# A change to a kernel

A Trainium2 kernel in raw Bass. Each change is traced through the code before it is run; then its result is given, and at the end why.

## The inputs

The reference program's inputs, by name, type and shape:

~~~text
x: float32 [32, 256, 256]
ctx_1024: float32 [32, 77, 256]
g_xattn: float32 [2]
g_ffn: float32 [2]
L0_xattn_Wq: float32 [256, 256]
L0_xattn_bq: float32 [256]
L0_xattn_Wkv: float32 [512, 256]
L0_xattn_bkv: float32 [512]
L0_xattn_Wo: float32 [256, 256]
L0_xattn_bo: float32 [256]
L0_ffn_w_freq_real: float32 [256, 256]
L0_ffn_w_freq_imag: float32 [256, 256]
L0_ffn_bias: float32 [256]
L1_xattn_wq: float32 [256, 256]
L1_xattn_wk: float32 [256, 256]
L1_xattn_wv: float32 [256, 256]
L1_xattn_wo: float32 [256, 256]
L1_xattn_rel_bias: float32 [32, 16]
L1_ffn_gate_w: float32 [8, 256]
L1_ffn_w_up: float32 [8, 512, 256]
L1_ffn_w_down: float32 [8, 256, 512]
L1_ffn_expert_bias: float32 [8]
~~~

## The kernel

This version passes the check below. Parts that the changes do not touch are left out, as marked.

~~~python
import math
from contextlib import ExitStack, contextmanager
import numpy as np
import concourse.bass as bass
from concourse import mybir
F32, F32R, BF16 = mybir.dt.float32, mybir.dt.float32r, mybir.dt.bfloat16
U32, I32 = mybir.dt.uint32, mybir.dt.int32
ALU, ACT, AX = mybir.AluOpType, mybir.ActivationFunctionType, mybir.AxisListType
P = 128
B, T, D = 32, 256, 256
S = 77
H, DH = 16, 16
G, HG = 2, 8
NC, NK = T // P, D // P
# ... lines 15 to 22 left out
TOK = B * T
PAIRS = B // 2
# ... lines 25 to 28 left out
ROW = D + 1
EPS = 1e-5
LINE = T + S - 1
# ... lines 32 to 39 left out
def constants():
# ... lines 41 to 49 left out
    before = p[:, None] < p[None, :]
    k = np.arange(LINE)
    hot = np.zeros((32, LINE))
    hot[buckets(S - 1 - k), k] = 1
    a = 2 * np.pi * (np.outer(np.arange(D), np.arange(D)) % D) / D
    f = np.float32
    return {
        "c_ident": ident.astype(f), "c_head_of_dim": head_of_dim.astype(f), "c_head_of_rest": head_of_rest.astype(f),
        "c_expand": expand.reshape(H, -1).astype(f), "c_before": before.astype(f), "c_hot": hot.astype(f),
# ... lines 59 to 62 left out
def build(nc, a, out):
# ... lines 64 to 71 left out
    with keep:
        sems = {}
        def sem(name):
            if name not in sems:
                sems[name] = keep.enter_context(nc.semaphore(name))
            return sems[name]
# ... lines 78 to 82 left out
        token_id = sbuf(keep, "token_id", [P, NC])
        gates = sbuf(keep, "gates", [P, 4])
        first_row = sbuf(keep, "first_row", [P, E])
        tile_table = sbuf(keep, "tile_table", [1, 2 * NT], I32)
        sb1 = lambda name, shape, dt=F32: sbuf(part1, name, shape, dt)
        w_hi = sb1("w_hi", [P, 9, NK, D], F32R)
        w_lo = sb1("w_lo", [P, 9, NK, D], F32R)
        wg_hi = sb1("wg_hi", [P, NK, E], F32R)
        wg_lo = sb1("wg_lo", [P, NK, E], F32R)
        wg_raw = sb1("wg_raw", [P, NK, E])
        head_of_dim = sb1("head_of_dim", [P, HG])
        head_of_rest = sb1("head_of_rest", [P, HG])
        expand = sb1("expand", [H, G, KEYS], F32R)
        ident_b = sb1("ident_b", [P, P], BF16)
        ident_r = sb1("ident_r", [P, P], F32R)
        before_b = sb1("before_b", [P, P], BF16)
        ones_b = sb1("ones_b", [P, P], BF16)
        iota_e = sb1("iota_e", [P, E])
        bq = sb1("bq", [P, G])
        bk = sb1("bk", [P, 2, G])
        bv_row = sb1("bv_row", [P, D])
        bo_row = sb1("bo_row", [P, D])
# ... lines 105 to 110 stand in the diff
        bias_t = sb1("bias_t", [P, NC, G, KEYS], BF16)
        x = [sb1(f"x{u}", [P, NC, D]) for u in range(2)]
        xn = [sb1(f"xn{u}", [P, NC, D]) for u in range(2)]
        x_end = sb1("x_end", [P, NC, D])
        xr = sb1("xr", [P, NC, D])
        stats = [sb1(f"stats{u}", [P, NC, 6]) for u in range(2)]
        mv = [sb1(f"mv{u}", [P, NC, 2]) for u in range(2)]
        var = [sb1(f"var{u}", [P, NC]) for u in range(2)]
        rstd = [sb1(f"rstd{u}", [P, NC]) for u in range(2)]
        t_hi = [sb1(f"t_hi{u}", [P, NK, T], F32R) for u in range(2)]
        t_lo = [sb1(f"t_lo{u}", [P, NK, T], F32R) for u in range(2)]
        q_hi = [sb1(f"q_hi{u}", [P, G, T], F32R) for u in range(2)]
        q_lo = [sb1(f"q_lo{u}", [P, G, T], F32R) for u in range(2)]
        ctx = [sb1(f"ctx{u}", [P, NK, S]) for u in range(2)]
        c_hi = sb1("c_hi", [P, NK, 2, 2 * S0 + REST], F32R)
        c_lo = sb1("c_lo", [P, NK, 2, 2 * S0 + REST], F32R)
        SP = S + 1
        k_hi = sb1("k_hi", [P, 2, G, 2, SP], F32R)
        k_lo = sb1("k_lo", [P, 2, G, 2, SP], F32R)
# ... lines 130 to 136 left out
        neg_mx = [sb1(f"neg_mx{u}", [H, T], F32R) for u in range(2)]
        pr = [sb1(f"pr{u}", [P, G, NJ, T]) for u in range(2)]
        pr_rest = [sb1(f"pr_rest{u}", [REST, G, T]) for u in range(2)]
# ... lines 140 to 142 left out
        score = sb1("score", [P, NC, E])
# ... lines 144 to 147 left out
        hot = sb1("hot", [P, 2, NC, E])
        hot_s = sb1("hot_s", [P, 2, NC, E])
        weight = [sb1(f"weight{u}", [P, 2, NC]) for u in range(2)]
# ... lines 151 to 155 left out
        routed = [sb1(f"routed{u}", [P, 2, NC, ROW]) for u in range(2)]
# ... lines 157 to 171 left out
        half_dve = sb1("half_dve", [P, 1])
        fft_in = pr[0][:].rearrange("p g j t -> p (g j t)").rearrange("p (n k d) -> p n k d", n=4, k=NK)
        w_raw = {w: pr[1][:].rearrange("p g j t -> p (g j t)").rearrange("p (n k d) -> p n k d", n=4, k=NK)[:, n]
                 for n, w in enumerate((WQ0, WK0, WO0, WV0))}
        w_raw |= {w: t[:] for w, t in ((WQ1, x[0]), (WK1, x[1]), (WO1, xn[0]), (WV1, xn[1]))}
        WEIGHTS = ((WQ0, "wq0_t"), (WK0, "wk0_t"), (WO0, "wo0_t"), (WV0, "wv0_t"),
                   (WQ1, "L1_xattn_wq"), (WK1, "L1_xattn_wk"), (WO1, "L1_xattn_wo"), (WV1, "L1_xattn_wv"))
        rflat = [r[:].rearrange("p j c d -> p (j c d)") for r in routed]
        fft_neg, fft_ut = (rflat[0][:, n * 512:(n + 1) * 512].rearrange("p (k d) -> p k d", k=NK) for n in range(2))
        fft_vt, wf_full = (rflat[1][:, n * 512:(n + 1) * 512].rearrange("p (k d) -> p k d", k=NK) for n in range(2))
        before_f = x_end[:, 0, 0:P]
        bias_f = pr[0][:].rearrange("p g j t -> p (g j) t")
        bias_rest_f = pr_rest[0][:]
        bias_t_f = pr[1][:].rearrange("p g j t -> p (g j t)").rearrange("p (c g h s) -> p c g h s", c=NC, g=G, h=HG)
        vflat = vb[:].rearrange("p l u n -> p (l u n)")
        expand_raw = vflat[0:H, 0:G * KEYS].rearrange("p (g n) -> p g n", g=G)
        hot_raw = vflat[0:32, 1280:1280 + LINE]
        line_sb = vflat[0:H, 2600:2600 + LINE]
        bias_t_rest_f = vflat[:, 2048:2048 + NC * G * REST].rearrange("p (c g h s) -> p c g h s", c=NC, g=G, h=HG)
# ... lines 191 to 197 stand in the diff
            return bass.AP(t, part0 * row + offset, [[row, parts], *dims])
        sb2 = lambda name, shape, dt=F32: sbuf(part2, name, shape, dt)
        part1.close()
        up_hi = sb2("up_hi", [P, E, NK * HID], F32R)
        up_lo = sb2("up_lo", [P, E, NK * HID], F32R)
        down_hi = sb2("down_hi", [P, E, NH * D], F32R)
        down_lo = sb2("down_lo", [P, E, NH * D], F32R)
        raw = [sb2(f"raw{i}", [P, 1024]) for i in range(4)]
        xe = [sb2(f"xe{i}", [P, ROW]) for i in range(DEEP)]
        ids = [sb2(f"ids{i}", [P, 1], U32) for i in range(DEEP)]
        xt_hi = [sb2(f"xt_hi{i}", [P, NK, P], F32R) for i in range(2)]
        xt_lo = [sb2(f"xt_lo{i}", [P, NK, P], F32R) for i in range(2)]
        relu = [sb2(f"relu{i}", [P, HID]) for i in range(2)]
        h = [sb2(f"h{i}", [P, HID]) for i in range(2)]
        ht_hi = [sb2(f"ht_hi{i}", [P, NH, P], F32R) for i in range(2)]
        ht_lo = [sb2(f"ht_lo{i}", [P, NH, P], F32R) for i in range(2)]
        y = [sb2(f"y{i}", [P, D]) for i in range(DEEP)]
        def passes(hi_a, lo_a, hi_b, lo_b):
# ... lines 216 to 220 left out
        def num(t, per, more):
            return t[0] * per + (t[1] * per + more)
        def wait(engine, name, value):
            if not isinstance(value, int) or value > 0:
                engine.wait_ge(sem(name), value)
        def half(do, a, early, slots):
            def fill(slot):
                for stage, *args in slots.get(slot, ()):
                    do[stage](*args)
# ... lines 230 to 248 left out
            fill(6)
            do["exp"](*a, 1)
            do["by_key"](*a, 2)
            do["exp"](*a, 2)
            fill(7)
            do["sums"](*a, 0, 0)
            do["sums"](*a, 0, 1)
            fill(8)
            do["sums"](*a, 1, 0)
            fill(9)
            do["sums"](*a, 1, 1)
            fill(10)
        def steps(*parts):
            return {n: [step for part in parts for step in part.get(n, ())] for n in range(1, 11)}
        def ffn_steps(u, t):
            return {1: [("turn", "a0", u, t, False)], 2: [("turn_low", "a0", u, t)], 3: [("output", 0, u, t)], 4: [("norm", 1, u, t)],
                    6: [("turn", "t1", u, t, False)], 7: [("turn_low", "t1", u, t), ("ffn", u, t)], 8: [("norm", 2, u, t)],
                    9: [("turn", "t2", u, t, False), ("turn_low", "t2", u, t)]}
        def router_steps(u, t, more):
# ... lines 268 to 283 stand in the diff
                half(do, (0, t, 0), True, steps(before, {4: [("values", 1, t)], 7: [("values_rest", 1, t)]}, spread_steps(0, 1, t), start_steps(1, t), after))
            def second_half(t, before):
                half(do, (1, t, 0), False, steps(before, ffn_steps(0, t), spread_steps(1, 0, t)))
            def third_half(t, more):
                n = (t[0], t[1] + 1)
                half(do, (0, t, 1), False, steps(ffn_steps(1, t), spread_steps(1, 1, t), {
                    5: [("split_ctx", 0, n), ("split_ctx", 1, n)], 7: [("keys", 0, n)]} if more else {}))
            def fourth_half(t, more):
                n = (t[0], t[1] + 1)
                extra = (spread_steps(0, 0, n), {3: [("keys", 1, n)], 4: [("values", 0, n)], 7: [("values_rest", 0, n)]},
                         start_steps(0, n)) if more else ()
                if more:
                    do["keys_taken"](n)
                half(do, (1, t, 1), True, steps(router_steps(0, t, more), *extra, choose_steps(0, t)))
            start = (0, 0)
            do["loads"](start)
            for u in range(2):
                do["load_x"](u, start)
            for u in range(2):
                do["split_ctx"](u, start)
            for l in range(2):
                do["keys"](l, start)
            for n in range(4):
                do["spread"](0, 0, start, n)
            do["values"](0, start)
            do["values_rest"](0, start)
            do["stats0"](0, start)
            do["norm"](0, 0, start)
            do["turn"]("t0", 0, start, False)
            do["turn_low"]("t0", 0, start)
            first_half(start, {}, {})
            second_half(start, {})
            with fori(0, PAIRS - 1) as it:
                t, n = (it, 0), (it, 1)
                do["loads"](n)
                third_half(t, True)
                do["load_x"](0, n)
                do["store_x"](0, t)
                fourth_half(t, True)
                do["load_x"](1, n)
                do["store_x"](1, t)
                first_half(n, steps(send_steps(0, t), router_steps(1, t, False)), choose_steps(1, t))
                second_half(n, send_steps(1, t))
            t = (PAIRS - 1, 0)
            third_half(t, False)
            do["store_x"](0, t)
            fourth_half(t, False)
            do["store_x"](1, t)
# ... lines 332 to 338 stand in the diff
            up(0, 0)
            x_turn(0, 1)
            h_turn(0, 0)
            up(0, 1)
            for j in range(1, DEEP):
                x_turn(0, j + 1)
                down(0, j - 1)
                h_turn(0, j)
                up(0, j + 1)
            with fori(0, NT // DEEP - 2) as k:
                for j in range(DEEP, 2 * DEEP):
                    x_turn(k, j + 1)
                    down(k, j - 1)
                    h_turn(k, j)
                    up(k, j + 1)
            k = NT // DEEP - 2
            for j in range(DEEP, 2 * DEEP):
                if j + 1 < 2 * DEEP:
                    x_turn(k, j + 1)
# ... lines 358 to 364 left out
        def _(sp):
# ... lines 366 to 394 left out
            for e in range(2):
                sp.dma_start(bias_f[e * S0:(e + 1) * S0],
                             bass.AP(line, e * LINE, [[1, S0], [2 * LINE, G * NJ], [1, T]])).then_inc(sem("tab_in"), 16)
            for hh in range(HG):
                sp.dma_start(bias_rest_f[hh * S1:(hh + 1) * S1],
                             bass.AP(line, hh * LINE + S0, [[1, S1], [HG * LINE, G], [1, T]])).then_inc(sem("tab_in"), 16)
# ... lines 401 to 403 left out
                    sp.dma_start(bias_t_f[:, c, g], bass.AP(line, start, [[1, P], [LINE, HG], [1, S0]])).then_inc(sem("tab_in"), 16)
                    sp.dma_start(bias_t_rest_f[:, c, g], bass.AP(line, start + S0, [[1, P], [LINE, HG], [1, S1]])).then_inc(sem("tab_in"), 16)
            sp.wait_ge(sem("zero_ready"), 2)
            sp.dma_start(acc[TOK:TOK + P, :], zero_rows[:, 0:D]).then_inc(sem("acc_zero"), 16)
            sp.wait_ge(sem("setup_vec"), 1)
            sp.wait_ge(sem("setup_act"), 1)
            def loads(t):
                for u in range(2):
                    wait(sp, f"c_hi_ready{u}", num(t, 1, 0))
                    wait(sp, f"c_lo_ready{u}", num(t, 1, 0))
                    sp.dma_start(ctx[u][:], a["ctx_t"][bass.ds(num(t, 2, u), 1), :, :]
                                 .rearrange("b (k p) s -> p (b k) s", p=P)).then_inc(sem(f"ctx_in{u}"), 16)
            def load_x(u, t):
                wait(sp, f"x_added{u}", num(t, 3, 0))
                sp.dma_start(x[u][:], a["x_rows"][bass.ds(num(t, 2 * T, u * T), T), :]
                             .rearrange("(c p) d -> p c d", p=P)).then_inc(sem(f"x_in{u}"), 16)
            def store_x(u, t):
                sp.wait_ge(sem(f"x_added{u}"), num(t, 3, 3))
                sp.dma_start(acc[bass.ds(num(t, 2 * T, u * T), T), :].rearrange("(c p) d -> p c d", p=P), x_end[:])\
# ... lines 423 to 428 stand in the diff
                sp.wait_ge(sem(f"x_out{u}"), PAIRS * 16)
                sp.wait_ge(sem(f"scattered{u}"), PAIRS * 64)
            sp.wait_ge(sem("table_ready"), 1)
            sp.wait_ge(sem("ended"), 16 * (E + 1))
            for n in range(2 * E):
                if n >= 4:
                    sp.wait_ge(sem("part_hi"), n - 3)
                    sp.wait_ge(sem("part_lo"), n - 3)
                name, k = (("w_up_t", NK), ("w_down_t", NH))[n % 2]
                sp.dma_start(raw[n % 4][:].rearrange("p (k n) -> p k n", k=k),
                             a[name][n // 2].rearrange("(k p) n -> p k n", p=P)).then_inc(sem(f"raw_in{n % 4}"), 16)
            def load(k, j):
                if j >= DEEP:
                    sp.wait_ge(sem("xe_used"), k * DEEP + (j - DEEP + 1))
                    sp.wait_ge(sem("ids_ready"), k * DEEP + (j - DEEP + 1))
                carrier(sp)
                row = sp.value_load(tile_table[0:1, bass.ds(k * DEEP + j, 1)], min_val=0, max_val=IDLE)
                sp.dma_start(xe[j % DEEP][:], sorted_rows[bass.ds(row, P), :]).then_inc(sem(f"xe_in{j % DEEP}"), 16)
            for j in range(DEEP):
                load(0, j)
            with sp.Fori(0, NT // DEEP - 1) as k:
                for j in range(DEEP):
                    load(k, DEEP + j)
# ... lines 452 to 457 stand in the diff
                      allow_small_or_imprecise_dtypes=True).then_inc(sem("consts"), 1)
            pool.iota(first_row[:], pattern=[[CAP, E]], base=0, channel_multiplier=0,
                      allow_small_or_imprecise_dtypes=True).then_inc(sem("consts"), 1)
            pool.iota(run[:], pattern=[[CAP, E]], base=0, channel_multiplier=0,
                      allow_small_or_imprecise_dtypes=True).then_inc(sem("consts"), 1)
            pool.iota(token_id[:], pattern=[[P, NC]], base=0, channel_multiplier=1,
                      allow_small_or_imprecise_dtypes=True).then_inc(sem("consts"), 1)
            pool.iota(tile_table[:, 0:NT], pattern=[[1, NT]], base=0, channel_multiplier=0).then_inc(sem("consts"), 1)
            pool.iota(own_row[:], pattern=[[0, 1]], base=0, channel_multiplier=1,
                      allow_small_or_imprecise_dtypes=True).then_inc(sem("consts"), 1)
            pool.memset(zero_rows[:, 0:D], 0.0).then_inc(sem("zero_ready"), 1)
            pool.iota(zero_rows[:, D:ROW], pattern=[[0, 1]], base=TOK, channel_multiplier=1,
                      allow_small_or_imprecise_dtypes=True).then_inc(sem("zero_ready"), 1)
            pool.wait_ge(sem("bias_t_ready"), 2)
            pool.wait_ge(sem("small_copied"), 5)
            pool.wait_ge(sem("line_done"), 1)
            pool.memset(vb[:], 0.0).then_inc(sem("vb_zero"), 1)
            pool.wait_ge(sem("vb_zero"), 1)
# ... lines 476 to 486 left out
            def split_ctx(u, t):
# ... lines 488 to 494 left out
                   .then_inc(sem(f"c_lo_ready{u}"), 1)
            def pow_var(s, u, t):
                pool.wait_ge(sem(f"var_ready{u}"), num(t, 4, s + 1))
                pool.tensor_tensor(rstd[u][:], var[u][:], half_power[:], ALU.pow).then_inc(sem(f"rstd_ready{u}"), 1)
            def norm(s, u, t):
                if s < 2:
                    pool.wait_ge(sem(f"xn_ready{u}"), num(t, 4, s + 1))
                    pool.tensor_tensor(x[u][:], x[u][:], (bo_row, ffn_row)[s][:, None, :].to_broadcast([P, NC, D]), ALU.add)\
                        .then_inc(sem(f"x_biased{u}"), 1)
            def spread(l, u, t, n):
                if n == 0:
                    pool.wait_ge(sem(f"k_hi_ready{l}"), num(t, 1, 1))
                    pool.wait_ge(sem(f"k_lo_ready{l}"), num(t, 1, 1))
                    wait(pool, f"sc_done{u}", num(t, 2 * (G + 1), (l - 1) * (G + 1)))
                to, k = ((kb_hi, k_hi), (kb_lo, k_lo))[n % 2]
                g = n // 2
                mask = head_of_dim[:, :, None]
                pool.tensor_tensor(to[:, l, u, g, 0:MAIN].rearrange("p (h s) -> p h s", h=HG),
                                   k[:, l, g, u, None, 0:S0].to_broadcast([P, HG, S0]), mask.to_broadcast([P, HG, S0]), ALU.mult)
# ... lines 514 to 519 stand in the diff
                pool.wait_ge(sem(f"id_ready{u}"), num(t, 1, 1))
                carrier(pool)
                for j in range(2):
                    for c in range(NC):
# ... lines 524 to 534 stand in the diff
            for e in range(E + 1):
                pool.indirect_dma_start(out=sorted_rows, out_offset=bass.IndirectOffsetOnAxis(ap=ends[:, e:e + 1], axis=0),
                                        in_=zero_rows[:], in_offset=None).then_inc(sem("ended"), 16)
            pool.wait_ge(sem("acc_zero"), 16)
            for u in range(2):
                pool.wait_ge(sem(f"x_out{u}"), 16 * PAIRS)
            with pool.Fori(0, NT // DEEP) as k:
                for j in range(DEEP):
                    pool.wait_ge(sem("y_ready"), k * DEEP + (j + 1))
                    pool.wait_ge(sem("ids_ready"), k * DEEP + (j + 1))
                    pool.wait_ge(sem("added"), k * (DEEP * 16) + j * 16)
                    carrier(pool)
                    pool.indirect_dma_start(out=acc, out_offset=bass.IndirectOffsetOnAxis(ap=ids[j][:], axis=0),
                                            in_=y[j][:], in_offset=None, compute_op=ALU.add).then_inc(sem("added"), 16)
            pool.wait_ge(sem("added"), NT * 16)
        @block.scalar
        def _(act):
            act.wait_ge(sem("small_in"), SMALL)
            act.activation(gates[:], gates[:], ACT.Tanh).then_inc(sem("gates_ready"), 1)
# ... lines 554 to 572 left out
            def split_ctx(u, t):
                act.wait_ge(sem(f"ctx_in{u}"), num(t, 16, 16))
                if u == 0:
                    wait(act, "v_done1", num(t, 2, 0))
# ... lines 577 to 580 left out
            def keys(l, t):
                act.wait_ge(sem(f"k_done{l}"), num(t, 1, 1))
                for u in range(2):
                    wait(act, f"kb_ready{l}{u}", num(t, 4, 0))
# ... lines 585 to 591 left out
            def queries(u, t, l):
                act.wait_ge(sem(f"q_done{u}"), num(t, 2, l + 1))
                for g in range(G):
                    act.activation(q_hi[u][:, g], bankA[:, g * T:(g + 1) * T], ACT.Identity,
                                   bias=bq[:, g:g + 1] if l == 0 else bk[:, 1, g:g + 1]).then_inc(sem(f"q_hi_ready{u}"), 1)
            def turn_max(u, t, l):
                act.wait_ge(sem(f"mt_done{u}"), num(t, 2, l + 1))
                act.activation(neg_mx[u][:], sc[0:H, 0, 0:T], ACT.Copy, scale=-1.0).then_inc(sem(f"neg_mx_ready{u}"), 1)
            def exp(u, t, l, g):
                scale = DH ** -0.5 if l == 0 else 1.0
                if g == 0:
                    wait(act, f"pvc_done{u}", num(t, 2 * NC, l * NC))
# ... lines 604 to 610 left out
            def choose(u, t):
# ... lines 612 to 614 left out
            def weigh(u, t):
                act.wait_ge(sem(f"weight_ready{u}"), num(t, 1, 1))
                wait(act, f"scattered{u}", num(t, 64, 0))
                for j in range(2):
                    for c in range(NC):
                        last = act.activation(routed[u][:, j, c, 0:D], xr[:, c, :], ACT.Copy, scale=weight[u][:, j, c:c + 1])
                last.then_inc(sem(f"routed_ready{u}"), 1)
            part1_order({"split_ctx": split_ctx, "keys": keys, "turn": turn, "queries": queries, "turn_max": turn_max,
                         "exp": exp, "choose": choose, "weigh": weigh}, act.Fori)
# ... lines 624 to 642 left out
        def _(dve):
            links = [0]
            def link(ins, t=(0, 0)):
                links[0] += 1
                ins.then_inc(sem("dve_link"), 1)
                dve.wait_ge(sem("dve_link"), links[0] if isinstance(t[0], int) else t[0] * LINKS + links[0])
            dve.wait_ge(sem("fft_in"), 64)
            dve.tensor_scalar(fft_neg, fft_in[:, 3], -1.0, None, ALU.mult).then_inc(sem("fft_uv_out"), 1)
# ... lines 651 to 656 left out
            link(dve.tensor_scalar(wf_gate[:], gates[:, 2:3], 1.0 / D, None, ALU.mult))
            link(dve.tensor_scalar(bo_row[:], bo_row[:], gates[:, 0:1], None, ALU.mult))
            link(dve.tensor_scalar(ffn_row[:], ffn_row[:], gates[:, 2:3], None, ALU.mult))
            dve.wait_ge(sem("w_in"), 16 * len(WEIGHTS))
            for n, (w, _name) in enumerate(WEIGHTS):
                dve.wait_ge(sem("w_hi_ready"), n + 1)
                scale = gates[:, WO.index(w):WO.index(w) + 1] if w in WO else 1.0
                last = dve.scalar_tensor_tensor(out=w_lo[:, w], in0=w_raw[w], scalar=scale, in1=w_hi[:, w],
                                                op0=ALU.mult, op1=ALU.subtract)
            last.then_inc(sem("w_split"), 1)
            dve.wait_ge(sem("small_copied"), 5)
            dve.tensor_tensor(wg_lo[:], wg_raw[:], wg_hi[:], ALU.subtract).then_inc(sem("w_split"), 1)
            dve.wait_ge(sem("fft_done"), 1)
            dve.tensor_scalar(wf_full, sc[:, 4, :].rearrange("p (k n) -> p k n", k=NK), wf_gate[:, 0:1], None, ALU.mult)\
                .then_inc(sem("wf_sum"), 1)
            dve.wait_ge(sem("wf_sum"), 1)
            dve.wait_ge(sem("w_hi_ready"), len(WEIGHTS) + 1)
            dve.tensor_tensor(w_lo[:, WF], wf_full, w_hi[:, WF], ALU.subtract).then_inc(sem("w_split"), 1)
            dve.wait_ge(sem("bias_hi_ready"), 2)
            dve.tensor_tensor(bias_lo[:, :, 0:NJ, :], bias_f[:].rearrange("p (g j) t -> p g j t", g=G), bias_hi[:, :, 0:NJ, :], ALU.subtract)
# ... lines 677 to 683 stand in the diff
                dve.wait_ge(sem(f"k_hi_ready{l}"), num(t, 1, 1))
                for g in range(G):
                    last = dve.scalar_tensor_tensor(
                        out=k_lo[:, l, g].rearrange("p u s -> p (u s)"), in0=(bankA, bankC)[l][:, g * 2 * SP:(g + 1) * 2 * SP],
                        scalar=bk[:, l, g:g + 1], in1=k_hi[:, l, g].rearrange("p u s -> p (u s)"), op0=ALU.add, op1=ALU.subtract)
                last.then_inc(sem(f"k_lo_ready{l}"), 1)
            def stats_of(s, u, t):
                rows = x_end if s == 3 else x[u]
                if s == 0:
                    dve.wait_ge(sem(f"x_in{u}"), num(t, 16, 16))
                for c in range(NC):
                    last = dve.bn_stats(stats[u][:, c], rows[:, c])
                link(last, t)
                carrier(dve)
                for c in range(NC):
                    last = dve.bn_aggr(mv[u][:, c], stats[u][:, c])
                link(last, t)
                dve.tensor_scalar(var[u][:], mv[u][:, :, 1], EPS, None, ALU.add).then_inc(sem(f"var_ready{u}"), 1)
            def norm(s, u, t):
                dve.wait_ge(sem(f"rstd_ready{u}"), num(t, 4, s + 1))
                if s == 3:
                    wait(dve, f"routed_ready{1 - u}", num(t, 1, u))
                rows, to = (x_end, xr) if s == 3 else (x[u], xn[u])
                for c in range(NC):
                    last = dve.tensor_scalar(to[:, c], rows[:, c], mv[u][:, c, 0:1], rstd[u][:, c:c + 1], ALU.subtract, ALU.mult)
# ... lines 709 to 713 left out
            def add_x(s, u, t):
# ... lines 715 to 717 left out
                else:
                    wait(dve, f"x_out{1 - u}", num(t, 16, 16 * u))
                dve.tensor_tensor((x_end if s == 2 else x[u])[:].rearrange("p c d -> p (c d)"), x[u][:].rearrange("p c d -> p (c d)"),
                                  bankB[:], ALU.add).then_inc(sem(f"x_added{u}"), 1)
                dve.wait_ge(sem(f"x_added{u}"), num(t, 3, s + 1))
                stats_of(s + 1, u, t)
            def values(u, t):
                dve.wait_ge(sem(f"v_done{u}"), num(t, 2, 1))
                for l in range(2):
                    for e in range(2):
# ... lines 728 to 730 left out
                        if l == 0:
                            last = dve.tensor_tensor(dst, src, view(bv_row, e * DH, pat, e * S0, S0), ALU.add)
# ... lines 733 to 735 left out
            def values_rest(u, t):
                dve.wait_ge(sem(f"v_done{u}"), num(t, 2, 2))
                wait(dve, f"v_ready{1 - u}", num(t, 2, 2 * u))
                link(dve.tensor_tensor(v_tmp[:], bankA[0:REST, 0:D], bv_row[0:REST, :], ALU.add), t)
                for g in range(G):
                    mask = head_of_rest[0:REST, :, None].to_broadcast([REST, HG, DH])
                    dve.tensor_tensor(vr[:, 0, u, g, :, 0:DH], v_tmp[:, g * P:(g + 1) * P].rearrange("p (h d) -> p h d", h=HG), mask, ALU.mult)
                    last = dve.tensor_tensor(vr[:, 1, u, g, :, 0:DH], bankA[0:REST, D + g * P:D + (g + 1) * P].rearrange("p (h d) -> p h d", h=HG), mask, ALU.mult)
                last.then_inc(sem(f"v_ready{u}"), 1)
            def queries_low(u, t, l, g):
                dve.wait_ge(sem(f"q_hi_ready{u}"), num(t, 2 * G, l * G + G))
                dve.scalar_tensor_tensor(
                    out=q_lo[u][:, g], in0=bankA[:, g * T:(g + 1) * T], scalar=bq[:, g:g + 1] if l == 0 else bk[:, 1, g:g + 1],
                    in1=q_hi[u][:, g], op0=ALU.add, op1=ALU.subtract).then_inc(sem(f"q_lo_ready{u}"), 1)
            def by_token(u, t, l, n):
                dve.wait_ge(sem(f"m_done{u}"), num(t, 10, l * 5 + n + 1))
                if n < NC * G:
                    b = TOKEN_BANKS[n]
                    c, g = b // G, b % G
                    dve.tensor_reduce(mx[u][:, c, g * HG:(g + 1) * HG], sc[:, b, :].rearrange("p (h s) -> p h s", h=HG),
                                      AX.X, ALU.max).then_inc(sem(f"m_read{u}"), 1)
                else:
                    dve.tensor_reduce(mx_rest[:].rearrange("p c h -> p (c h)"), sc[:, 4, 0:NC * G * REST].rearrange("p (h s) -> p h s", s=S1),
                                      AX.X, ALU.max).then_inc(sem(f"m_read{u}"), 1)
            def join_max(u, t, l):
                dve.wait_ge(sem(f"m_read{u}"), num(t, 10, l * 5 + 5))
                dve.tensor_tensor(mx[u][:], mx[u][:], mx_rest[:], ALU.max).then_inc(sem(f"mx_ready{u}"), 1)
            def sums(u, t, l, c, g):
                if g == 0:
                    return
                o = sc[:, c, 0:H * VW].rearrange("p (h v) -> p h v", v=VW)
                dve.wait_ge(sem(f"pvc_done{u}"), num(t, 2 * NC, l * NC + c + 1))
                link(dve.reciprocal(rden[:, c], o[:, :, DH]), t)
                dve.tensor_tensor(xn[u][:, c].rearrange("p (h d) -> p h d", d=DH), o[:, :, 0:DH],
                                  rden[:, c, :, None].to_broadcast([P, H, DH]), ALU.mult).then_inc(sem(f"attn_ready{u}"), 1)
# ... lines 771 to 776 stand in the diff
                for c in range(NC):
                    last = dve.max(top[:, c], biased[:, c])
                link(last, t)
                carrier(dve)
# ... lines 781 to 787 stand in the diff
                                             top_f[:, :, j:j + 1].to_broadcast([P, NC, E]), ALU.is_equal)
# ... lines 789 to 804 stand in the diff
                link(dve.tensor_tensor(place_e[:], ranks[:, 0:NC * E].rearrange("p (c e) -> p c e", c=NC),
                                       run[:, None, :].to_broadcast([P, NC, E]), ALU.add), t)
                link(dve.tensor_tensor(place_e[:, 1], ranks[:, NC * E:NC * E + E], place_e[:, 1], ALU.add), t)
                for c in range(NC):
                    link(dve.tensor_tensor(run[:], ranks[:, (NC + c) * E:(NC + c + 1) * E], run[:], ALU.add), t)
                for j in range(2):
# ... lines 811 to 816 stand in the diff
                before = links[0]
                with dve.Fori(start, end) as it:
                    yield it
                    assert links[0] - before == LINKS, links[0] - before
                links[0] = before + (end - start) * LINKS
            part1_order({
# ... lines 823 to 829 stand in the diff
            after(dve.tensor_scalar(ends_f[:, 0:E], run[:], own_row[:, 0:1], None, ALU.add))
            after(dve.tensor_scalar(ends_f[:, E:E + 1], own_row[:], float(IDLE), None, ALU.add))
            dve.tensor_copy(ends[:], ends_f[:]).then_inc(sem("ends_ready"), 1)
            after(dve.tensor_tensor(count[:], run[:], first_row[:], ALU.subtract))
            after(dve.tensor_scalar(count_i[:], count[:], float(P - 1), None, ALU.add))
            after(dve.tensor_scalar(tiles_i[:], count_i[:], P.bit_length() - 1, None, ALU.arith_shift_right))
            after(dve.tensor_copy(tiles_f[:], tiles_i[:]))
            after(dve.tensor_copy(until[:, 0:1], tiles_f[:, 0:1]))
            for e in range(1, E):
                after(dve.tensor_tensor(until[:, e:e + 1], until[:, e - 1:e], tiles_f[:, e:e + 1], ALU.add))
            after(dve.scalar_tensor_tensor(out=shift[:, 1:E], in0=until[:, 0:E - 1], scalar=float(-P), in1=first_row[:, 1:E],
                                           op0=ALU.mult, op1=ALU.add))
            after(dve.tensor_copy(step_of[:, 0:1], shift[:, 1:2]))
            after(dve.tensor_tensor(step_of[:, 1:E - 1], shift[:, 2:E], shift[:, 1:E - 1], ALU.subtract))
            after(dve.tensor_scalar(rows_f[:], tile_no[:], float(P), None, ALU.mult))
            after(dve.tensor_scalar(expert_f[:], tile_no[:], until[0:1, 0:1], None, ALU.is_ge))
            for e in range(1, E):
                after(dve.tensor_scalar(past[:], tile_no[:], until[0:1, e - 1:e], None, ALU.is_ge))
                after(dve.scalar_tensor_tensor(out=rows_f[:], in0=past[:], scalar=step_of[0:1, e - 1:e], in1=rows_f[:],
                                               op0=ALU.mult, op1=ALU.add))
                if e > 1:
                    after(dve.tensor_tensor(expert_f[:], expert_f[:], past[:], ALU.add))
            after(dve.tensor_scalar(past[:], tile_no[:], until[0:1, E - 1:E], None, ALU.is_lt))
            after(dve.tensor_scalar(rows_f[:], rows_f[:], float(-IDLE), None, ALU.add))
            after(dve.tensor_tensor(rows_f[:], rows_f[:], past[:], ALU.mult))
            after(dve.tensor_scalar(rows_f[:], rows_f[:], float(IDLE), None, ALU.add))
# ... lines 856 to 869 left out
            def up_part(k, j):
                dve.wait_ge(sem("relu_ready"), k * DEEP + (j + 1))
                dve.scalar_tensor_tensor(out=h[j % 2][:], in0=sc[:, 2 + j % 2, :], scalar=0.0, in1=relu[j % 2][:], op0=ALU.max, op1=ALU.mult)\
# ... lines 873 to 879 left out
        def _(pe):
# ... lines 881 to 899 left out
            def keys(l, t):
# ... lines 901 to 903 left out
                if l == 0:
                    wait(pe, "q_lo_ready0", num(t, 2 * G, 0))
# ... lines 906 to 913 left out
            def values(u, t):
                if u == 0:
                    wait(pe, "q_lo_ready1", num(t, 2 * G, 0))
# ... lines 917 to 925 left out
            def turn(name, u, t, more):
# ... lines 927 to 935 left out
                for k in range(NK):
                    for c in range(NC):
                        last = pe.transpose(bankC[:, k * T + c * P:k * T + (c + 1) * P], rows[:, c, k * P:(k + 1) * P], ident[:])
# ... lines 939 to 949 left out
            def output(l, u, t):
                if (u, l) == (0, 0):
                    wait(pe, "place_ready1", num(t, 1, 0))
                if (u, l) == (1, 1):
                    pe.wait_ge(sem("place_ready0"), num(t, 1, 1))
                rows_by(f"a{l}", u, WO[l], t)
            def ffn(u, t):
                rows_by("t1", u, WF, t)
            def queries(u, t, l):
# ... lines 959 to 961 left out
                for g in range(G):
                    part = slice(g * P, (g + 1) * P)
                    last = product(bankA[:, g * T:(g + 1) * T],
                                   [(w[:, WQ[l], k, part], m[:, k]) for k in range(NK) for w, m in passes(w_hi, w_lo, t_hi[u], t_lo[u])])
                last.then_inc(sem(f"q_done{u}"), 1)
            def by_token(u, t, l, n):
# ... lines 968 to 971 left out
                if n in (1, 3):
                    wait(pe, f"attn_ready{1 - u}", num(t, 2 * NC, (l + u) * NC - (n == 1)))
# ... lines 974 to 986 left out
            def by_key(u, t, l, g):
# ... lines 988 to 991 left out
                for gg, j in [(g, j) for j in range(NJ)] if g < G else [(n, NJ) for n in range(G)]:
                    rows = P if j < NJ else REST
                    dst = sc[:, 2 * gg + j // 2, (j % 2) * T:(j % 2 + 1) * T] if j < NJ else sc[0:REST, 4, gg * T:(gg + 1) * T]
# ... lines 995 to 1011 left out
            def gate(u, t):
# ... lines 1013 to 1018 left out
            def places(u, t):
                pe.wait_ge(sem(f"hot_ready{u}"), num(t, 1, 1))
# ... lines 1021 to 1026 left out
            part1_order({
                "keys": keys, "keys_taken": keys_taken, "values": values, "values_rest": values_rest, "turn": turn, "output": output, "ffn": ffn,
                "queries": queries, "by_token": by_token, "turn_max": turn_max, "by_key": by_key, "sums": sums, "gate": gate,
                "places": places,
# ... lines 1031 to 1065 left out
def kernel(**inputs):
# ... lines 1067 to 1071 left out
    arrays["wq0_t"] = arrays.pop("L0_xattn_Wq").T
    arrays["wk0_t"] = kv[:D].T
    arrays["wv0_t"] = kv[D:].T
    arrays["wo0_t"] = arrays.pop("L0_xattn_Wo").T
    arrays["w_gate_t"] = arrays.pop("L1_ffn_gate_w").T
# ... lines 1077 to 1086 left out
    return result[:TOK].reshape(B, T, D)
~~~

## The check

Each version is built for the chip and then run in the instruction-level simulator with its race detector on. The run must end, and the outputs must be finite and agree with the reference within bounds. A version can fail by a data race, a semaphore race, a deadlock, NaN or inf, wrong values, a read of memory that it has not written, or a refusal by the build. The simulator fills memory that was never written with NaN and refuses most reads of bytes that still belong to an earlier tile. The race detector takes semaphore waits and drains, with what follows from them, as order. Queue order serves between TensorE's matmuls and transposes, except in the row-tile case below; on another engine it does not order a compute instruction's write after an earlier compute instruction's read, whatever the distance. It also counts as data races, when nothing orders them, two engines on one PSUM bank and 32-partition quadrant, reads included; two matmuls from different row tiles of one tiling mode into one bank and quadrant; and two Pool instructions in which different Q7 cores both read or both write the same 16 partitions, the cores being counted from each operand's start partition. A wait on an engine's compute instruction covers its earlier compute instructions. Most reads of SBUF or PSUM bytes last written under another tensor's name are refused, padding included.

## Change 1, to the kernel above

~~~diff
--- before.py
+++ after.py
@@ -105,6 +105,7 @@
         ffn_row = sb1("ffn_row", [P, D])
         eb_row = sb1("eb_row", [P, E])
         table = sb1("table", [32, H])
+        rows_each = sb1("rows_each", [P, NC])
         half_power = sb1("half_power", [P, NC])
         bias_hi = sb1("bias_hi", [P, G, NJ + 1, T], F32R)
         bias_lo = sb1("bias_lo", [P, G, NJ + 1, T], F32R)
@@ -191,7 +192,7 @@
         bank_ht = (sc[:, 4], bankC[:])
         SMALL = 16 * 16
         TABLES = 16 * (2 + HG + 4 * NC)
-        LINKS = 56
+        LINKS = 52
         TOKEN_BANKS = (2, 0, 3, 1)
         def view(t, offset, dims, part0=0, parts=P):
             row = t[:].ap[0][0]
@@ -268,16 +269,16 @@
             return {1: [("turn", "a1", u, t, False)], 2: [("turn_low", "a1", u, t)], 3: [("output", 1, u, t)], 4: [("norm", 3, u, t)],
                     6: [("turn", "t3", u, t, more)], 7: [("turn_low", "t3", u, t)], 8: [("gate", u, t), ("choose", u, t)]}
         def choose_steps(u, t):
-            return {10: [("weights", u, t)]}
+            return {9: [("columns", u, t)], 10: [("places", u, t), ("weights", u, t)]}
         def send_steps(u, t):
-            return {1: [("places", u, t)], 3: [("weigh", u, t)], 5: [("send", u, t)]}
+            return {2: [("weigh", u, t)], 3: [("send", u, t)]}
         def start_steps(u, t):
             return {5: [("stats0", u, t)], 7: [("norm", 0, u, t)], 8: [("turn", "t0", u, t, False)], 9: [("turn_low", "t0", u, t)]}
         def spread_steps(l, u, t):
             return {4: [("spread", l, u, t, 0)], 6: [("spread", l, u, t, 1)], 8: [("spread", l, u, t, 2), ("spread", l, u, t, 3)]}
         def part1_order(do, fori):
             every = ("queries", "by_token", "join_max", "queries_low", "turn_max", "by_key", "exp", "sums", "turn", "turn_low", "output",
-                     "norm", "ffn", "gate", "choose", "weights", "places", "stats0", "spread", "weigh", "send", "split_ctx", "keys", "values",
+                     "norm", "ffn", "gate", "choose", "columns", "weights", "places", "stats0", "spread", "weigh", "send", "split_ctx", "keys", "values",
                      "values_rest", "keys_taken", "loads", "load_x", "store_x")
             do = {name: do.get(name, lambda *args: None) for name in every}
             def first_half(t, before, after):
@@ -332,7 +333,7 @@
             for slot in steps(send_steps(0, t), router_steps(1, t, False), choose_steps(1, t)).values():
                 for stage, *args in slot:
                     do[stage](*args)
-            for stage in ("places", "weigh", "send"):
+            for stage in ("weigh", "send"):
                 do[stage](1, t)
         def in_order(fori, up, x_turn, down, h_turn):
             x_turn(0, 0)
@@ -423,6 +424,7 @@
                   .then_inc(sem(f"x_out{u}"), 16)
             part1_order({"loads": loads, "load_x": load_x, "store_x": store_x}, sp.Fori)
             sp.wait_ge(sem("ranks_done1"), PAIRS)
+            sp.wait_ge(sem("id_next"), 2 * PAIRS)
             sp.wait_ge(sem("place_ready1"), PAIRS)
             for u in range(2):
                 sp.wait_ge(sem(f"routed_ready{u}"), PAIRS)
@@ -452,6 +454,7 @@
         @block.gpsimd
         def _(pool):
             pool.memset(half_power[:], -0.5).then_inc(sem("consts"), 1)
+            pool.memset(rows_each[:], float(T)).then_inc(sem("consts"), 1)
             pool.memset(bk[:, 1, :], 0.0).then_inc(sem("consts"), 1)
             pool.memset(ones_b[:], 1.0).then_inc(sem("consts"), 1)
             pool.iota(iota_e[:], pattern=[[1, E]], base=0, channel_multiplier=0,
@@ -514,6 +517,26 @@
                 pool.tensor_tensor(to[:, l, u, g, MAIN:KEYS].rearrange("p (h s) -> p h s", h=HG),
                                    k[:, l, g, u, None, S0:S].to_broadcast([P, HG, S1]), mask.to_broadcast([P, HG, S1]), ALU.mult)\
                     .then_inc(sem(f"kb_ready{l}{u}"), 1)
+            def weights(u, t):
+                pool.wait_ge(sem(f"hot_ready{u}"), num(t, 1, 1))
+                wait(pool, f"routed_ready{u}", num(t, 1, 0))
+                wait(pool, f"scattered{u}", num(t, 64, 0))
+                for j in range(2):
+                    last = pool.tensor_tensor(hot_s[:, j], hot[:, j], score[:], ALU.mult)
+                last.then_inc(sem(f"halved{u}"), 1)
+                step = 1
+                for width in (4, 2):
+                    pool.wait_ge(sem(f"halved{u}"), num(t, 3, step))
+                    pool.tensor_tensor(hot_s[:, :, :, 0:width], hot_s[:, :, :, 0:width], hot_s[:, :, :, width:2 * width], ALU.add)\
+                        .then_inc(sem(f"halved{u}"), 1)
+                    step += 1
+                pool.wait_ge(sem(f"halved{u}"), num(t, 3, 3))
+                pool.tensor_tensor(weight[u][:], hot_s[:, :, :, 0], hot_s[:, :, :, 1], ALU.add).then_inc(sem(f"weight_ready{u}"), 1)
+                for j in range(2):
+                    last = pool.tensor_copy(routed[u][:, j, :, D], token_id[:])
+                last.then_inc(sem(f"id_ready{u}"), 1)
+                pool.wait_ge(sem(f"id_ready{u}"), num(t, 1, 1))
+                pool.tensor_tensor(token_id[:], token_id[:], rows_each[:], ALU.add).then_inc(sem("id_next"), 1)
             def send(u, t):
                 pool.wait_ge(sem(f"place_ready{u}"), num(t, 1, 1))
                 pool.wait_ge(sem(f"routed_ready{u}"), num(t, 1, 1))
@@ -524,11 +547,11 @@
                         pool.indirect_dma_start(
                             out=sorted_rows, out_offset=bass.IndirectOffsetOnAxis(ap=place[u][:, j, c:c + 1], axis=0),
                             in_=routed[u][:, j, c, :], in_offset=None).then_inc(sem(f"scattered{u}"), 16)
-            pool.wait_ge(sem("consts"), 9)
+            pool.wait_ge(sem("consts"), 10)
             pool.wait_ge(sem("setup_vec"), 1)
             part1_order({
                 "split_ctx": split_ctx, "stats0": lambda u, t: pow_var(0, u, t), "output": lambda l, u, t: pow_var(2 * l + 1, u, t),
-                "ffn": lambda u, t: pow_var(2, u, t), "norm": norm, "spread": spread, "send": send,
+                "ffn": lambda u, t: pow_var(2, u, t), "norm": norm, "spread": spread, "weights": weights, "send": send,
             }, pool.Fori)
             pool.wait_ge(sem("ends_ready"), 1)
             pool.wait_ge(sem("zero_ready"), 2)
@@ -677,7 +700,7 @@
             dve.tensor_tensor(bias_lo[0:REST, :, NJ, :], bias_rest_f, bias_hi[0:REST, :, NJ, :], ALU.subtract).then_inc(sem("bias_lo_ready"), 1)
             dve.wait_ge(sem("bias_t_ready"), 2)
             dve.wait_ge(sem("bias_lo_ready"), 1)
-            dve.wait_ge(sem("consts"), 9)
+            dve.wait_ge(sem("consts"), 10)
             dve.tensor_copy(half_dve[:], gates[:, 0:1]).then_inc(sem("setup_vec"), 1)
             dve.wait_ge(sem("v_ones"), 16)
             def keys(l, t):
@@ -771,6 +794,7 @@
             def choose(u, t):
                 dve.wait_ge(sem(f"es_ready{u}"), num(t, 1, 1))
                 link(dve.tensor_scalar(e1[:], es[u][:], 1.0, None, ALU.add), t)
+                wait(dve, f"weight_ready{1 - u}", num(t, 1, u))
                 link(dve.reciprocal(score[:], e1[:]), t)
                 link(dve.tensor_tensor(biased[:], score[:], eb_row[:, None, :].to_broadcast([P, NC, E]), ALU.add), t)
                 carrier(dve)
@@ -781,7 +805,7 @@
                 for c in range(NC):
                     last = dve.max_index(top_i[:, c], top[:, c], biased[:, c])
                 link(last, t)
-            def weights(u, t):
+            def columns(u, t):
                 link(dve.tensor_copy(top_f[:], top_i[:, :, 0:2]), t)
                 for j in range(2):
                     last = dve.tensor_tensor(hot[:, j], iota_e[:, None, :].to_broadcast([P, NC, E]),
@@ -789,16 +813,6 @@
                 link(last, t)
                 wait(dve, f"ranks_done{1 - u}", num(t, 1, u))
                 dve.tensor_tensor(hot_sum[:], hot[:, 0], hot[:, 1], ALU.add).then_inc(sem(f"hot_ready{u}"), 1)
-                for j in range(2):
-                    last = dve.tensor_tensor(hot_s[:, j], hot[:, j], score[:], ALU.mult)
-                link(last, t)
-                wait(dve, f"routed_ready{u}", num(t, 1, 0))
-                wait(dve, f"scattered{u}", num(t, 64, 0))
-                dve.tensor_reduce(weight[u][:], hot_s[:], AX.X, ALU.add).then_inc(sem(f"weight_ready{u}"), 1)
-                for j in range(2):
-                    last = dve.tensor_copy(routed[u][:, j, :, D], token_id[:])
-                last.then_inc(sem(f"id_ready{u}"), 1)
-                link(dve.tensor_scalar(token_id[:], token_id[:], float(T), None, ALU.add), t)
             def places(u, t):
                 dve.wait_ge(sem(f"ranks_done{u}"), num(t, 1, 1))
                 ranks = bankB
@@ -811,6 +825,7 @@
                     last = dve.tensor_tensor(hot_p[:, j], hot[:, j], place_e[:], ALU.mult)
                 link(last, t)
                 link(dve.tensor_reduce(place_f[:], hot_p[:], AX.X, ALU.add), t)
+                wait(dve, f"scattered{u}", num(t, 64, 0))
                 dve.tensor_copy(place[u][:], place_f[:]).then_inc(sem(f"place_ready{u}"), 1)
             @contextmanager
             def loop(start, end):
@@ -823,7 +838,7 @@
                 "keys": keys, "stats0": lambda u, t: stats_of(0, u, t), "norm": norm, "turn_low": turn_low,
                 "output": lambda l, u, t: add_x(2 * l, u, t), "ffn": lambda u, t: add_x(1, u, t), "values": values,
                 "values_rest": values_rest, "queries_low": queries_low, "by_token": by_token, "join_max": join_max, "sums": sums,
-                "choose": choose, "weights": weights, "places": places,
+                "choose": choose, "columns": columns, "places": places,
             }, loop)
             after = link
             after(dve.tensor_copy(tile_no[:], tile_table[:, 0:NT]))
~~~

### Trace

1. The hunks in order.
 - New `rows_each` [P, NC], part 1, 8 bytes a partition.
 - `LINKS` goes from 56 to 52.
 - `choose_steps`: slot 9 `columns`, slot 10 `places` then `weights`. `send_steps`: `weigh` in slot 2, `send` in slot 3. `every` gains `columns`.
 - The tail drops `places` for u=1.
 - SP waits for `id_next` >= 2*PAIRS.
 - Pool gets a memset of `rows_each` with one more `consts` increment; both printed waits become 10.
 - Pool gets `weights`: `hot_s`, `hot`, `score`, `weight[u]`, `routed[u][..., D]`, `token_id`, semaphores `halved{u}`, `weight_ready{u}`, `id_ready{u}`, `id_next`.
 - DVE `choose` waits for `weight_ready{1-u}`; `weights` shrinks to `columns`; `places` waits for `scattered{u}`; the stage table is updated.

2. LINKS. Per user, the old `weights` held four `link` calls: the `top_f` copy, the `hot` pair, the `hot_s` pair, and the `token_id` update. `columns` keeps the first two. Two users per trip lose 4, so 56 - 4 = 52. A trip still holds `choose`, `columns` and `places` once for u=0 (fourth half) and once for u=1 (first half of n). The assertion in `loop` holds, and `t[0] * LINKS + links[0]` stays consistent because t and n both carry `it`.

3. `consts`. The increments are half_power, rows_each, bk, ones_b, iota_e, first_row, run, token_id, tile_table and own_row: 10. Pool and DVE wait for 10. Whether a left-out line waits for a smaller count is not printed. `rows_each` and `token_id` are written before their first read by the Pool wait for 10.

4. Pool halving. E must be 8 for widths 4, 2 and a final 0+1. `dve.max` over an `[NC, E]` row with a top-8 result fits, and the defining line is left out. The increments of `halved0` per call are the product pair (one), width 4 and width 2: three. At t=0 the waits are 1, 2, 3; at t=5 they are 16, 17, 18. Each read of `hot_s` waits for the Pool write before it. The Trainium skill says consecutive Pool instructions are no barrier between cores; here every operand also starts at partition 0, so each core stays on its own 16 partitions. The first of the two products has no increment, but the wait on the second covers it. In place, each add reads and writes the same elements 0:width while width:2*width is only read. No partial overlap arises.

5. Is `hot_s` rewritten by `weights(1, t)` while the last add of `weights(0, t)` still reads it? Queue order on Pool does not settle it. Between them stands `pool.wait_ge(sem(f"id_ready{u}"), num(t, 1, 1))`, on an instruction issued after that add, so the add is covered. Closed.

6. `token_id`. The copies read it, `id_ready` is waited for, then it is updated with an increment of `id_next`. Nothing on Pool waits for `id_next`. Can the next call's copies read a stale value? Before them the next call waits for `halved{1-u}` on products issued later than the update, which covers it. The sequence is 0, 256, 512, ..., one step per user in order u=0, u=1, so pair t user u sees 512t + 256u, as `num(t, 2T, u*T)` wants.

7. `hot` and `score` now cross from DVE to Pool. `hot_ready{u}` comes after the links on `hot` and `score`, so Pool reads finished data. For overwriting: `choose(1, t)` waits for `weight_ready0` >= t+1 before writing `score`; `choose(0, t)` waits for `weight_ready1` >= t, the previous pair. The instruction carrying `weight_ready` follows the products, so both reads are covered. `columns` rewrites `hot` only after `choose`. At t=0, u=0 the value is 0 and the wait is met at once, with no earlier reader. DVE's own reads of `hot` in `hot_sum` and `hot_p` are covered by later `link` waits.

8. `hot_sum` is read by PE. `columns(u)` keeps `ranks_done{1-u}` >= t + u. The ranks for the other user are issued in the previous `places`, now earlier than before. Closed.

9. `weight[u]` and `routed[u]`. Pool waits for `routed_ready{u}` >= t, so ACT has read the old `weight[u]`, and for `scattered{u}` >= 64t, so all four DMAs of the previous pair have fully landed. Four DMAs of 16 give 64. ACT `weigh` writes columns 0:D and Pool writes column D; they are disjoint. `send` waits for `place_ready`, `routed_ready` and `id_ready`. At setup `routed` serves as fft scratch; its users on PE and ACT are over by `fft_done` and `w_hi_ready`, which DVE waits for before `setup_vec`, and Pool waits for `setup_vec`.

10. `place[u]`. The removed `weights` carried the `scattered{u}` wait that also protected `place[u]`. Was it lost? No: `places` has `wait(dve, f"scattered{u}", num(t, 64, 0))` directly before the `place[u]` copy.

11. bankB and the earlier `places`. In the fourth half, PE writes ranks for u=0 in slot 10. An earlier bankB user is `output(1, 0)` in slot 3, read by `add_x` on DVE before `columns`, whose `hot_ready0` PE waits for. The next printed bankB writer is `output(1, 1, t)` in slot 3 of the next first half, guarded by `place_ready0` >= t+1. For u=1, ranks go in slot 10 of the first half of n; next is `output(0, 0, n)`, guarded by `place_ready1` >= t+1. The copy that increments `place_ready` follows the DVE reads of the ranks. No two engines meet on the bank. The gate's bank is in left-out lines, but `es_ready` precedes `choose` and so precedes `hot_ready`.

12. `xr`. `weigh(0, t)` in slot 2 reads it; `norm(3, 1, t)` in slot 4 waits for `routed_ready0` >= t+1. `norm(3, 0, n)` waits for `routed_ready1` >= t+1, from slot 2 of the second half. Covered.

13. Deadlock. Taking the common order of stages, PE `places(u)` waits on `columns` one slot earlier. DVE `places` waits on PE's same stage, and PE's does not wait on DVE's. Pool `weights` waits on `columns` and on the previous pair's `weigh` and `send`. `choose(1, t)` waits on Pool `weights(0, t)` in the preceding half; `choose(0, n)` waits on `weights(1, t)` of the half before. ACT `weigh` and Pool `send` in slots 2 and 3 follow slot 10. Every wait points backward. In the tail, slots 2 and 3 serve u=0, slots 9 and 10 produce u=1, then `weigh(1)` and `send(1)` run. `id_next` reaches 2*PAIRS = 32.

14. Handover to part 2. SP's wait for `id_next` covers the last Pool accesses to `score`, `hot`, `hot_s`, `weight` and `rows_each`. `place_ready1` covers DVE, `routed_ready` ACT, and `scattered` the DMAs.

15. Legality. Pool `tensor_tensor` with mult and add and `tensor_copy` work on SBUF fp32 only; no PSUM operand appears. The halving operands have three free dimensions, as the passing `bias_lo` subtraction has on DVE. Each sum has a single nonzero term, so the tree sum is exact.

16. Weighing. No race, stale read or cycle was found. The riskiest new access is Pool's read of `hot` and `score` against DVE's next write, closed by `wait(dve, f"weight_ready{1 - u}", num(t, 1, u))`; next is bankB under the earlier `places`, closed by the `place_ready` waits in `output`. What remains is in unprinted lines: other `consts` waits and the total semaphore count, which grows by three. The forecast is a pass.

Verdict before the run: it passes the check (chance of passing: 86 in 100).

### Result

The version passed the check.

## Why change 1 passed

A near version failed with a data race:

~~~text
RaceCondition: Single-core race (core 0)
WRITE(place0) without proper synchronization with prior op READ(place0) that updates scattered0 to 16, but this WRITE only waited on scattered0 >= 0.
Prior Instruction I-587 :  PL DMACopy out=[dt.float32@sorted_rows_set:[[257, 66688], [1, 257]]] in=[dt.float32@routed0_set:[[1028, 128], [1, 257]], dt.uint32@place0_set:[[4, 128], [1, 1]], R[Pool_last_index_585]] queue=qPoolDynamic mode=Copy oob_is_err=True cce_op=AluOpType.bypass single_packet=False ant_dge_precooked=False  update:S[scattered0]+=16
[cut]
~~~

From that version to this one (the hunks that bear on the fault; 7 others are left out):

~~~diff
--- before.py
+++ after.py
@@ -823,4 +826,5 @@
                 link(last, t)
                 link(dve.tensor_reduce(place_f[:], hot_p[:], AX.X, ALU.add), t)
+                wait(dve, f"scattered{u}", num(t, 64, 0))
                 dve.tensor_copy(place[u][:], place_f[:]).then_inc(sem(f"place_ready{u}"), 1)
             @contextmanager
~~~

The place most easily broken is the reuse of `place[u]`. The four indirect DMAs in `send` read it as their offsets. In the passing kernel, DVE's `weights` ran before `places` for the same user and pair, and held `wait(dve, f"scattered{u}", num(t, 64, 0))`. That wait protected `routed[u]` and also the later copy into `place[u]`.

The change moves `weights` to Pool and puts `places` in the same slot as `weights`. Pool's own `scattered{u}` wait orders only Pool's writes, not DVE's copy. The version keeps the order with a new wait directly before `dve.tensor_copy(place[u][:], place_f[:])`. Each pair adds 4 x 16 = 64, so 64t means that every earlier scatter has landed.

The near version lacks that line. Its message names the pair: WRITE(place0) against the READ by a Pool DMA copy that raises `scattered0`, with the write having waited only for `scattered0 >= 0`. The deciding rule comes from the code and the message. The Trainium skill's DMA page supports it: only the full completion count says that a DMA is done.

The move of `hot` and `score` is held by `hot_ready{u}` one way and `wait(dve, f"weight_ready{1 - u}", num(t, 1, u))` the other.

The trace in hindsight. The forecast was right. Step 10 decided it: it found the lost `scattered{u}` protection and the line that restores it. Step 16 ranked `hot` and `score` as riskiest, while the near version's run broke on `place0`.

Step 13 is false in "`choose(0, n)` waits on `weights(1, t)` of the half before". `weights(1, t)` runs in `first_half(n, ...)`, and `choose(0, n)` in the next `fourth_half`, with the second and third halves between, so it is three halves earlier. The wait still points backward.

Steps 3, 4, 11 and 13 leaned partly on left-out lines: other `consts` waits, the value of E, the gate's bank, and PE's `places`. The pass settles for the simulator that these doubts, and the semaphore count, bring no failure. The chip was not run.

To carry over. When a block that holds a DMA-completion wait moves to another engine or slot, list every buffer that the old wait protected through queue position, including DMA offset operands, and check that each remaining writer is still ordered behind the full count, by a wait of its own or by what follows from other waits and drains.
